# A change to a kernel

A Trainium2 kernel in Tile for eight cores. Each change is traced through the code before it is run; then its result is given, and at the end why.

## The inputs

From the reference program:

~~~python
kernel_name = 'mk_flamingo_gated_d1_seqx_r2_1afa08'
~~~

The reference program's inputs, by name, type and shape, before any split over the cores:

~~~text
x: bfloat16 [4, 2048, 512]
ctx_1024: bfloat16 [4, 77, 512]
g_xattn: bfloat16 [1]
g_ffn: bfloat16 [1]
L0_xattn_ln_gamma: bfloat16 [512]
L0_xattn_ln_beta: bfloat16 [512]
L0_xattn_w_q: bfloat16 [512, 1024]
L0_xattn_w_kv: bfloat16 [512, 2048]
L0_xattn_w_out: bfloat16 [1024, 512]
L0_xattn_b_out: bfloat16 [512]
L0_xattn_gate: bfloat16 [1]
L0_ffn_gate_w: bfloat16 [10, 512]
L0_ffn_gate_b: bfloat16 [10]
L0_ffn_expert_w: bfloat16 [8, 512, 512]
L0_ffn_expert_b: bfloat16 [8, 512]
~~~

## The kernel

This version passes the check below. Lines that stand in the diff are not repeated here, as marked.

~~~python
from concourse import mybir, bass
from concourse.libnrt import PhysicalAddress, get_dma_mask_from_physical, logical_to_physical_core_id
from concourse.masks import make_identity
BF = mybir.dt.bfloat16
F32 = mybir.dt.float32
ET = mybir.EngineType
ALU = mybir.AluOpType
ACTF = mybir.ActivationFunctionType
AX = mybir.AxisListType
NT = 8
D = 512
H = 16
SK = 77
E = 8
NE = 10
# ... lines 16 to 21 stand in the diff
        "ctx_1024": (("core_a", "core_b"), None, None),
    }
def _route(arm):
    dst = logical_to_physical_core_id(arm.logical - arm.logical % 8)
    pa = PhysicalAddress.from_phys(dst)
    return dict(pid=pa.pnc, routing_id=pa.rid,
                dma_engine_mask=get_dma_mask_from_physical(arm.pa.phys, dst))
def _arrivals(arm):
    base = arm.logical - arm.logical % 8
    return sum(get_dma_mask_from_physical(logical_to_physical_core_id(base + r), arm.pa.phys).bit_count()
               for r in range(1, 8))
def kernel(tc, ins, outs):
    nc = tc.nc
    xf = ins["x"][:, :, :].flatten_outer_dims()
    ctx = ins["ctx_1024"][:, :, :].flatten_outer_dims()
    wq, wkv, wout = ins["L0_xattn_w_q"], ins["L0_xattn_w_kv"], ins["L0_xattn_w_out"]
# ... lines 38 to 43 stand in the diff
        tc.tile_pool(name="dram", bufs=1, space=bass.MemoryType.DRAM) as dp,
        tc.psum_pool(name="ps_s", bufs=3) as ps_s,
        tc.psum_pool(name="ps_mm", bufs=3) as ps_mm,
        tc.psum_pool(name="ps_tr", bufs=2) as ps_tr,
    ):
        ctx_sb = cp.tile([SK, D], BF, name="ctx_sb")
        nc.sync.dma_start(out=ctx_sb[:], in_=ctx)
        x_sb = [cp.tile([128, D], BF, name=f"x{t}") for t in range(NT)]
        wkv_v = wkv[:, :].rearrange("(a p) n -> p a n", p=128)
# ... lines 53 to 61 stand in the diff
        nc.sync.dma_start(out=lnp[4:8, :], in_=ins["L0_xattn_ln_beta"][:].rearrange("(a p) -> a p", p=128))
        wq_v = wq[:, :].rearrange("(a p) n -> p a n", p=128)
        for a in range(4):
            nc.sync.dma_start(out=wk_sb[a][:], in_=wkv_v[:, a, 0:1024])
        for t in range(1, 4):
            nc.sync.dma_start(out=x_sb[t][:], in_=xf[t * 128:(t + 1) * 128, :])
        for a in range(4):
            nc.sync.dma_start(out=wq_sb[a][:], in_=wq_v[:, a, :])
        gsc = cp.tile([128, 3], BF, name="gsc")
        for i, nm in enumerate(("g_xattn", "L0_xattn_gate", "g_ffn")):
            nc.sync.dma_start(out=gsc[:, i:i + 1], in_=ins[nm][:].unsqueeze(0).to_broadcast([128, 1]))
        bo_sb = cp.tile([1, D], BF, name="bo_sb")
        nc.sync.dma_start(out=bo_sb[:], in_=ins["L0_xattn_b_out"][:].unsqueeze(0))
        gw_sb = cp.tile([NE, D], BF, name="gw_sb")
        nc.sync.dma_start(out=gw_sb[:], in_=gw[:, :])
        gbr = cp.tile([1, NE], BF, name="gbr")
        nc.sync.dma_start(out=gbr[:], in_=gb[:].unsqueeze(0))
        eb_sb = cp.tile([E, D], BF, name="eb_sb")
        nc.sync.dma_start(out=eb_sb[:], in_=eb[:, :])
        for a in range(4):
            nc.sync.dma_start(out=wv_sb[a][:], in_=wkv_v[:, a, 1024:2048])
        wo_v = wout[:, :].rearrange("(a p) n -> p a n", p=128)
        for a in range(0, 8, 4):
# ... lines 85 to 92 stand in the diff
        nc.gpsimd.memset(mhalf[:], -0.5)
        ones1 = cp.tile([1, 128], BF, name="ones1")
        nc.gpsimd.memset(ones1[:], 1.0)
        e80 = cp.tile([1, 128], BF, name="e80")
        nc.gpsimd.memset(e80[:], 0.0)
        nc.gpsimd.memset(e80[:, PACK - 9 * 128:PACK - 9 * 128 + 1], 1.0)
        kbd = cp.tile([128, 8, 2 * SK], BF, name="kbd")
        nc.gpsimd.memset(kbd[:], 0.0)
# ... lines 101 to 112 stand in the diff
        nc.tensor.transpose(lnT_ps[:, 0, 0:8], lnp[:, :], ident[0:8, 0:8])
        gamT = cp.tile([128, 4], F32, name="gamT")
        nc.vector.tensor_copy(gamT[:], lnT_ps[:, 0, 0:4])
        betT = cp.tile([128, 4], BF, name="betT")
        nc.vector.tensor_copy(betT[:], lnT_ps[:, 0, 4:8])
        cT_ps = tr_tile()
        for a in range(4):
# ... lines 120 to 139 stand in the diff
            mv = wp.tile([128, 2], F32, name="mv", bufs=4)
            nc.vector.bn_aggr(mv[:], st[:])
# ... lines 142 to 152 stand in the diff
                for a in range(4):
                    nc.tensor.matmul(bq_ps[:, p:p + 1], lhsT=wq_sb[a][:, p * 128:(p + 1) * 128], rhs=betT[:, a:a + 1],
# ... lines 155 to 327 stand in the diff
~~~

## The check

Each version is built for the chip and then run in the instruction-level simulator with its race detector on. The run must end, and the outputs must be finite and agree with the reference within bounds. A version can fail by a data race, a semaphore race, a deadlock, NaN or inf, wrong values, a read of memory that it has not written, or a refusal by the build. The simulator fills memory that was never written with NaN and refuses most reads of bytes that still belong to an earlier tile. Tile gives a tile its slot at its first write; tiles of one tag take their slots in the order in which the code first writes them, while other ready work may be reordered; a deadlock over slots is found when the kernel is built.

## Change 1, to the kernel above

~~~diff
--- before.py
+++ after.py
@@ -16,6 +16,14 @@
 PACK = H * SK
 NB = 10
 EPS = 1e-5
+NS = 6
+CAP = NS * 128
+NSLOT = (2 * CAP - E) // 128 + E
+DUMP = E * CAP
+GDUMP = NSLOT * 128
+XROWS = -(-(DUMP + 128) // 512) * 512
+I32 = mybir.dt.int32
+U32 = mybir.dt.uint32
 def input_shard_spec():
     return {
         "x": (("core_a", "core_b"), "hbm", None),
@@ -38,6 +46,7 @@
     ew, eb = ins["L0_ffn_expert_w"], ins["L0_ffn_expert_b"]
     gw, gb = ins["L0_ffn_gate_w"], ins["L0_ffn_gate_b"]
     outf = outs[0][:, :, :].flatten_outer_dims()
+    Sync = mybir.DependencyInfo(mybir.DependencyClass.Sync, mybir.DependencyReason.DATA)
     with (
         tc.sbuf_pool(name="const", bufs=1) as cp,
         tc.sbuf_pool(name="work", bufs=2) as wp,
@@ -53,9 +62,8 @@
         wk_sb = [cp.tile([128, 1024], BF, name=f"wk{a}") for a in range(4)]
         wv_sb = [cp.tile([128, 1024], BF, name=f"wv{a}") for a in range(4)]
         wq_sb = [cp.tile([128, 1024], BF, name=f"wq{a}") for a in range(4)]
-        wqg = wq_sb
         wo_sb = cp.tile([128, 8, D], BF, name="wo_sb")
-        ew_sb = [cp.tile([128, 4, D], BF, name=f"ew{e}") for e in range(E)]
+        ew_sb = cp.tile([128, E, 4, D], BF, name="ew_sb")
         lnp = cp.tile([8, 128], BF, name="lnp")
         nc.sync.dma_start(out=x_sb[0][:], in_=xf[0:128, :])
         nc.sync.dma_start(out=lnp[0:4, :], in_=ins["L0_xattn_ln_gamma"][:].rearrange("(a p) -> a p", p=128))
@@ -85,8 +93,16 @@
             nc.sync.dma_start(out=wo_sb[:, a:a + 4, :], in_=wo_v[:, a:a + 4, :])
         for t in range(4, NT):
             nc.sync.dma_start(out=x_sb[t][:], in_=xf[t * 128:(t + 1) * 128, :])
+        zero = cp.tile([128, 4 * D], BF, name="zero")
+        nc.vector.memset(zero[:], 0.0)
+        xs_d = dp.tile([XROWS, D], BF, name="xs_d")
+        ys_d = dp.tile([GDUMP + 128, D], BF, name="ys_d")
+        nz = XROWS // 512
+        nc.sync.dma_start(out=xs_d[:, :].rearrange("(p r) d -> p (r d)", p=128).rearrange("p (n z) -> p n z", n=nz),
+                          in_=zero[:].unsqueeze(1).to_broadcast([128, nz, 4 * D]))
+        nc.sync.dma_start(out=ys_d[GDUMP:, :], in_=zero[:, 0:D])
         for e in range(E):
-            nc.sync.dma_start(out=ew_sb[e][:], in_=ew[e, :, :].rearrange("(a p) n -> p a n", p=128))
+            nc.sync.dma_start(out=ew_sb[:, e, :, :], in_=ew[e, :, :].rearrange("(a p) n -> p a n", p=128))
         ident = cp.tile([128, 128], BF, name="ident")
         make_identity(nc, ident[:])
         mhalf = cp.tile([128, 1], F32, name="mhalf")
@@ -101,12 +117,41 @@
         VW_PAD = 128 + 2 * SK + 128
         vbd = cp.tile([128, 8, VW_PAD], BF, name="vbd")
         nc.gpsimd.memset(vbd[:], 0.0)
+        P_bufs = [cp.tile([128, NB * 128], BF, name=f"P{i}") for i in range(2)]
+        for i in range(2):
+            nc.gpsimd.memset(P_bufs[i][:, PACK:], 0.0)
+            nc.gpsimd.memset(P_bufs[i][:, PACK:PACK + 1], 1.0)
+        onesb = cp.tile([128, 128], BF, name="onesb")
+        nc.gpsimd.memset(onesb[:], 1.0)
+        tri = cp.tile([128, 128], BF, name="tri")
+        nc.gpsimd.affine_select(out=tri[:], in_=onesb[:], pattern=[[1, 128]], compare_op=ALU.is_gt,
+                                fill=0.0, base=0, channel_multiplier=-1)
+        iota10 = cp.tile([128, NE], F32, name="iota10")
+        nc.gpsimd.iota(iota10[:], [[1, NE]], base=0, channel_multiplier=0, allow_small_or_imprecise_dtypes=True)
+        ebase = cp.tile([128, E], F32, name="ebase")
+        nc.gpsimd.iota(ebase[:], [[CAP, E]], base=0, channel_multiplier=0, allow_small_or_imprecise_dtypes=True)
+        k128 = cp.tile([1, NS], F32, name="k128")
+        nc.gpsimd.iota(k128[:], [[128, NS]], base=0, channel_multiplier=0, allow_small_or_imprecise_dtypes=True)
+        siota = cp.tile([1, NSLOT], F32, name="siota")
+        nc.gpsimd.iota(siota[:], [[1, NSLOT]], base=0, channel_multiplier=0, allow_small_or_imprecise_dtypes=True)
+        piota = cp.tile([E, 1], F32, name="piota")
+        nc.gpsimd.iota(piota[:], [[0, 1]], base=0, channel_multiplier=1, allow_small_or_imprecise_dtypes=True)
+        ones8 = cp.tile([1, E], F32, name="ones8")
+        nc.gpsimd.memset(ones8[:], 1.0)
+        ones1f = cp.tile([1, 128], F32, name="ones1f")
+        nc.gpsimd.memset(ones1f[:], 1.0)
+        pos = [cp.tile([128, NE], F32, name=f"pos{t}") for t in range(NS)]
+        for t in range(NS):
+            nc.gpsimd.memset(pos[t][:, E:], 1.0e6)
+        eew = [cp.tile([128, 2], F32, name=f"eew{t}") for t in range(NT)]
+        for t in range(NT):
+            nc.gpsimd.memset(eew[t][:], 1.0)
         th = cp.tile([128, 3], F32, name="th")
         nc.scalar.activation(th[:], gsc[:], ACTF.Tanh)
         t1 = cp.tile([128, 1], F32, name="t1")
         nc.vector.tensor_tensor(t1[:], th[:, 0:1], th[:, 1:2], ALU.mult)
-        def tr_tile():
-            return ps_tr.tile([128, 8, 128], BF, name="tr")
+        def tr_tile(shape=(128, 8, 128), dt=BF):
+            return ps_tr.tile(list(shape), dt, name="tr")
         def mm_tile():
             return ps_mm.tile([128, D], F32, name="mm")
         lnT_ps = tr_tile()
@@ -120,20 +165,24 @@
             nc.tensor.transpose(cT_ps[:, a, 0:SK], ctx_sb[:, a * 128:(a + 1) * 128], ident[0:SK, 0:SK])
         ctxT = cp.tile([128, 4, SK], BF, name="ctxT")
         nc.vector.tensor_copy(ctxT[:], cT_ps[:, 0:4, 0:SK])
-        for p in range(8):
-            kp = mm_tile()
-            for a in range(4):
-                nc.tensor.matmul(kp[:, 0:SK], lhsT=wk_sb[a][:, p * 128:(p + 1) * 128], rhs=ctxT[:, a, :],
-                                 start=(a == 0), stop=(a == 3))
-            nc.scalar.mul(kbd[0:64, p, 0:SK], kp[0:64, 0:SK], 0.125)
-            nc.vector.tensor_scalar(kbd[64:128, p, SK:2 * SK], kp[64:128, 0:SK], 0.125, None, ALU.mult)
         xT = [cp.tile([128, 4, 512], BF, name=f"xT{h}") for h in range(2)]
+        qT = [cp.tile([128, 8, 512], BF, name=f"qT{h}") for h in range(2)]
+        bq = cp.tile([128, 8], F32, name="bq")
+        vw = [cp.tile([128, D], BF, name=f"vw{b}") for b in range(NB)]
+        gwT = cp.tile([128, 4, NE], BF, name="gwT")
         def rstd_of(var_ap, eps2, scl):
             v2 = wp.tile([128, 1], F32, name="v2", bufs=4)
             nc.gpsimd.tensor_scalar(v2[:], var_ap, scl, eps2, ALU.mult, ALU.add)
             r = wp.tile([128, 1], F32, name="rstd", bufs=4)
             nc.gpsimd.tensor_tensor(r[:], v2[:], mhalf[:], ALU.pow)
             return r
+        def prep_k(p):
+            kp = mm_tile()
+            for a in range(4):
+                nc.tensor.matmul(kp[:, 0:SK], lhsT=wk_sb[a][:, p * 128:(p + 1) * 128], rhs=ctxT[:, a, :],
+                                 start=(a == 0), stop=(a == 3))
+            nc.scalar.mul(kbd[0:64, p, 0:SK], kp[0:64, 0:SK], 0.125)
+            nc.vector.tensor_scalar(kbd[64:128, p, SK:2 * SK], kp[64:128, 0:SK], 0.125, None, ALU.mult)
         def ln1(t):
             st = wp.tile([128, 6], F32, name="st", bufs=4)
             nc.vector.bn_stats(st[:], x_sb[t][:])
@@ -142,11 +191,12 @@
             r = rstd_of(mv[:, 1:2], EPS * EPS, 1.0 + EPS)
             xn = wp.tile([128, D], BF, name="xn", bufs=3)
             nc.vector.tensor_scalar(xn[:], x_sb[t][:], mv[:, 0:1], r[:], ALU.subtract, ALU.mult)
+            return xn
+        def ln1_t(t, xn):
             tp = tr_tile()
             for a in range(4):
                 nc.tensor.transpose(tp[:, a, :], xn[:, a * 128:(a + 1) * 128], ident[:])
             nc.scalar.copy(xT[t // 4][:, :, (t % 4) * 128:(t % 4 + 1) * 128], tp[:, 0:4, :])
-        bq = cp.tile([128, 8], F32, name="bq")
         def prep_wq():
             bq_ps = mm_tile()
             for p in range(8):
@@ -155,173 +205,391 @@
                                      start=(a == 0), stop=(a == 3))
             nc.vector.tensor_copy(bq[:], bq_ps[:, 0:8])
             for a in range(4):
-                nc.vector.tensor_scalar(wqg[a][:], wq_sb[a][:], gamT[:, a:a + 1], None, ALU.mult)
-        qT = [cp.tile([128, 8, 512], BF, name=f"qT{h}") for h in range(2)]
-        def qproj(h):
-            for p in range(8):
-                qp = mm_tile()
-                for a in range(4):
-                    nc.tensor.matmul(qp[:], lhsT=wqg[a][:, p * 128:(p + 1) * 128], rhs=xT[h][:, a, :],
-                                     start=(a == 0), stop=(a == 3))
-                nc.scalar.activation(qT[h][:, p, :], qp[:], ACTF.Identity, bias=bq[:, p:p + 1])
-        vw = [cp.tile([128, D], BF, name=f"vw{b}") for b in range(NB)]
-        def prep_v():
-            for p in range(8):
-                vp = mm_tile()
-                for a in range(4):
-                    nc.tensor.matmul(vp[:, 0:SK], lhsT=wv_sb[a][:, p * 128:(p + 1) * 128], rhs=ctxT[:, a, :],
-                                     start=(a == 0), stop=(a == 3))
-                nc.scalar.copy(vbd[0:64, p, 128:128 + SK], vp[0:64, 0:SK])
-                nc.vector.tensor_copy(vbd[64:128, p, 128 + SK:128 + 2 * SK], vp[64:128, 0:SK])
-            for b in range(NB):
-                lo, hi = b * 128, min((b + 1) * 128, PACK)
-                pairs = [p for p in range(8) if p * 2 * SK < hi and (p + 1) * 2 * SK > lo]
-                vwp = mm_tile()
-                for i, p in enumerate(pairs):
-                    off = 128 + lo - p * 2 * SK
-                    w = min(128, VW_PAD - off)
-                    last = i == len(pairs) - 1 and b != NB - 1
-                    nc.tensor.matmul(vwp[:], lhsT=vbd[:, p, off:off + 128], rhs=wo_sb[:, p, :],
-                                     start=(i == 0), stop=last)
-                if b == NB - 1:
-                    nc.tensor.matmul(vwp[:], lhsT=e80[:], rhs=bo_sb[:], start=False, stop=True)
-                if b % 2:
-                    nc.scalar.activation(vw[b][:], vwp[:], ACTF.Copy, scale=t1[:])
-                else:
-                    nc.vector.tensor_scalar(vw[b][:], vwp[:], t1[:], None, ALU.mult)
-        gwT = cp.tile([128, 4, NE], BF, name="gwT")
+                nc.vector.tensor_scalar(wq_sb[a][:], wq_sb[a][:], gamT[:, a:a + 1], None, ALU.mult)
+        def qproj(h, p):
+            qp = mm_tile()
+            for a in range(4):
+                nc.tensor.matmul(qp[:], lhsT=wq_sb[a][:, p * 128:(p + 1) * 128], rhs=xT[h][:, a, :],
+                                 start=(a == 0), stop=(a == 3))
+            nc.scalar.activation(qT[h][:, p, :], qp[:], ACTF.Identity, bias=bq[:, p:p + 1])
+        def prep_v(p):
+            vp = mm_tile()
+            for a in range(4):
+                nc.tensor.matmul(vp[:, 0:SK], lhsT=wv_sb[a][:, p * 128:(p + 1) * 128], rhs=ctxT[:, a, :],
+                                 start=(a == 0), stop=(a == 3))
+            nc.scalar.copy(vbd[0:64, p, 128:128 + SK], vp[0:64, 0:SK])
+            nc.vector.tensor_copy(vbd[64:128, p, 128 + SK:128 + 2 * SK], vp[64:128, 0:SK])
+        def prep_vw(b):
+            lo, hi = b * 128, min((b + 1) * 128, PACK)
+            pairs = [p for p in range(8) if p * 2 * SK < hi and (p + 1) * 2 * SK > lo]
+            vwp = mm_tile()
+            for i, p in enumerate(pairs):
+                off = 128 + lo - p * 2 * SK
+                last = i == len(pairs) - 1 and b != NB - 1
+                nc.tensor.matmul(vwp[:], lhsT=vbd[:, p, off:off + 128], rhs=wo_sb[:, p, :],
+                                 start=(i == 0), stop=last)
+            if b == NB - 1:
+                nc.tensor.matmul(vwp[:], lhsT=e80[:], rhs=bo_sb[:], start=False, stop=True)
+            if b % 2:
+                nc.scalar.activation(vw[b][:], vwp[:], ACTF.Copy, scale=t1[:])
+            else:
+                nc.vector.tensor_scalar(vw[b][:], vwp[:], t1[:], None, ALU.mult)
         def prep_gate():
             gp = tr_tile()
             for a in range(4):
                 nc.tensor.transpose(gp[:, a, 0:NE], gw_sb[:, a * 128:(a + 1) * 128], ident[0:NE, 0:NE])
             nc.vector.tensor_copy(gwT[:], gp[:, 0:4, 0:NE])
         BANKS = [(0, 3), (3, 6), (6, 8)]
-        P_bufs = [cp.tile([128, PACK + 1], BF, name=f"P{i}") for i in range(2)]
-        for i in range(2):
-            nc.gpsimd.memset(P_bufs[i][:, PACK:PACK + 1], 1.0)
-        def attention(t):
+        st_ = [dict() for _ in range(NT)]
+        def att_scores(t):
             h, tt = t // 4, (t % 4) * 128
-            S = wp.tile([128, PACK], F32, name="S")
-            nm = wp.tile([128, H], F32, name="nm")
-            P = P_bufs[t % 2]
-            sm = wp.tile([128, H], F32, name="sm")
+            z = st_[t]
+            z["nm"] = wp.tile([128, H], BF, name="nm")
+            z["sm"] = wp.tile([128, H], F32, name="sm")
+            z["sp"] = []
             for (p0, p1) in BANKS:
-                sp = ps_s.tile([128, 3, 2 * SK], F32, name="sp")
                 n = p1 - p0
+                sp = ps_s.tile([128, 3 * 2 * SK], F32, name="sp")
+                z["sp"].append(sp)
                 for p in range(p0, p1):
-                    nc.tensor.matmul(sp[:, p - p0, :], lhsT=qT[h][:, p, tt:tt + 128], rhs=kbd[:, p, :],
-                                     start=True, stop=True)
-                spv = sp[:, 0:n, :].rearrange("q a (b k) -> q (a b) k", k=SK)
-                hs = slice(2 * p0, 2 * p1)
-                cs = slice(2 * p0 * SK, 2 * p1 * SK)
-                nc.vector.tensor_reduce(nm[:, hs], spv, AX.X, ALU.max, negate=True)
-                nc.vector.tensor_tensor(S[:, cs].rearrange("q (h k) -> q h k", k=SK), spv,
-                                        nm[:, hs].unsqueeze(2).to_broadcast([128, 2 * n, SK]), ALU.add)
-                Pu = wp.tile([128, 6 * SK], BF, name="Pu", bufs=4)
-                pw = 2 * n * SK
-                nc.scalar.activation(Pu[:, 0:pw], S[:, cs], ACTF.Exp)
-                nc.vector.tensor_reduce(sm[:, hs], Pu[:, 0:pw].rearrange("q (h k) -> q h k", k=SK), AX.X, ALU.add)
-                nc.vector.reciprocal(sm[:, hs], sm[:, hs])
-                nc.gpsimd.tensor_tensor(P[:, cs].rearrange("q (h k) -> q h k", k=SK),
-                                        Pu[:, 0:pw].rearrange("q (h k) -> q h k", k=SK),
-                                        sm[:, hs].unsqueeze(2).to_broadcast([128, 2 * n, SK]), ALU.mult)
-            pT = wp.tile([128, NB, 128], BF, name="pT")
-            for b0, b1 in ((0, 5), (5, 10)):
+                    nc.tensor.matmul(sp[:, (p - p0) * 2 * SK:(p - p0 + 1) * 2 * SK], lhsT=qT[h][:, p, tt:tt + 128],
+                                     rhs=kbd[:, p, :], start=(p == p0), stop=(p == p1 - 1))
+                nc.vector.tensor_reduce(z["nm"][:, 2 * p0:2 * p1],
+                                        sp[:, 0:n * 2 * SK].rearrange("q (h k) -> q h k", k=SK),
+                                        AX.X, ALU.max, negate=True)
+        def att_exp(t, i):
+            z = st_[t]
+            p0, p1 = BANKS[i]
+            n = 2 * (p1 - p0)
+            sp = z["sp"][i]
+            nc.tensor.matmul(sp[:, 0:n * SK], lhsT=ident[:],
+                             rhs=z["nm"][:, 2 * p0:2 * p1].unsqueeze(2).to_broadcast([128, n, SK]),
+                             start=False, stop=True, skip_group_check=True)
+            Pu = wp.tile([128, 6 * SK], BF, name="Pu", bufs=4)
+            z.setdefault("Pu", []).append(Pu)
+            nc.scalar.activation(Pu[:, 0:n * SK], sp[:, 0:n * SK], ACTF.Exp)
+        def att_norm(t, i):
+            z = st_[t]
+            p0, p1 = BANKS[i]
+            n = 2 * (p1 - p0)
+            Pv = z["Pu"][i][:, 0:n * SK].rearrange("q (h k) -> q h k", k=SK)
+            smv = z["sm"][:, 2 * p0:2 * p1]
+            nc.vector.tensor_reduce(smv, Pv, AX.X, ALU.add)
+            nc.vector.reciprocal(smv, smv)
+            nc.gpsimd.tensor_tensor(P_bufs[t % 2][:, 2 * p0 * SK:2 * p1 * SK].rearrange("q (h k) -> q h k", k=SK),
+                                    Pv, smv.unsqueeze(2).to_broadcast([128, n, SK]), ALU.mult)
+        def att_pt(t):
+            z = st_[t]
+            z["pT"] = wp.tile([128, NB, 128], BF, name="pT")
+            for b0 in (0, 5):
                 tp = tr_tile()
-                for b in range(b0, b1):
-                    w = min(128, PACK + 1 - b * 128)
-                    nc.tensor.transpose(tp[0:w, b - b0, :], P[:, b * 128:b * 128 + w], ident[:])
-                full = b1 if b1 < NB else b1 - 1
-                nc.scalar.copy(pT[:, b0:full, :], tp[:, 0:full - b0, :])
-                if full < b1:
-                    nc.scalar.copy(pT[0:w, full, :], tp[0:w, full - b0, :])
-            op = mm_tile()
-            for b in range(NB):
-                w = min(128, PACK + 1 - b * 128)
-                nc.tensor.matmul(op[:], lhsT=pT[0:w, b, :], rhs=vw[b][0:w, :], start=(b == 0), stop=(b == NB - 1))
-            x1 = wp.tile([128, D], F32, name="x1", bufs=3)
-            nc.vector.tensor_tensor(x1[:], op[:], x_sb[t][:], ALU.add)
-            return x1
-        def ffn(t, x1, y):
+                for b in range(b0, b0 + 5):
+                    nc.tensor.transpose(tp[:, b - b0, :], P_bufs[t % 2][:, b * 128:(b + 1) * 128], ident[:])
+                nc.scalar.copy(z["pT"][:, b0:b0 + 5, :], tp[:, 0:5, :])
+        def att_pv(t, b0, b1):
+            z = st_[t]
+            if b0 == 0:
+                z["op"] = mm_tile()
+            for b in range(b0, b1):
+                nc.tensor.matmul(z["op"][:], lhsT=z["pT"][:, b, :], rhs=vw[b][:], start=(b == 0), stop=(b == NB - 1))
+        x1s = [cp.tile([128, D], F32, name=f"xr{t}") for t in range(NT)]
+        def ln2_stats(t):
+            z = st_[t]
+            x1 = x1s[t]
+            nc.vector.tensor_tensor(x1[:], z["op"][:], x_sb[t][:], ALU.add)
             st = wp.tile([128, 6], F32, name="st2", bufs=2)
             nc.vector.bn_stats(st[:], x1[:])
             mv = wp.tile([128, 2], F32, name="mv2", bufs=2)
             nc.vector.bn_aggr(mv[:], st[:])
-            r = rstd_of(mv[:, 1:2], EPS, 1.0)
-            xn = wp.tile([128, D], BF, name="xn2", bufs=2)
-            nc.vector.tensor_scalar(xn[:], x1[:], mv[:, 0:1], r[:], ALU.subtract, ALU.mult)
+            z["mv"], z["r"] = mv, rstd_of(mv[:, 1:2], EPS, 1.0)
+        def ln2_norm(t):
+            z = st_[t]
+            xn = wp.tile([128, D], BF, name="xn2", bufs=3)
+            nc.vector.tensor_scalar(xn[:], x1s[t][:], z["mv"][:, 0:1], z["r"][:], ALU.subtract, ALU.mult)
+            z["xn"] = xn
+        def ln2_t(t):
+            z = st_[t]
             tp = tr_tile()
             for a in range(4):
-                nc.tensor.transpose(tp[:, a, :], xn[:, a * 128:(a + 1) * 128], ident[:])
+                nc.tensor.transpose(tp[:, a, :], z["xn"][:, a * 128:(a + 1) * 128], ident[:])
             xnT = wp.tile([128, 4, 128], BF, name="xnT", bufs=3)
             nc.scalar.copy(xnT[:], tp[:, 0:4, :])
-            lp = mm_tile()
-            for a in range(4):
-                nc.tensor.matmul(lp[:, 0:NE], lhsT=xnT[:, a, :], rhs=gwT[:, a, :], start=(a == 0), stop=False)
-            nc.tensor.matmul(lp[:, 0:NE], lhsT=ones1[:], rhs=gbr[:], start=False, stop=True)
+            z["xnT"] = xnT
+        def gate(t):
+            z = st_[t]
+            lp = tr_tile([128, NE], F32)
+            for a in range(4):
+                nc.tensor.matmul(lp[:], lhsT=z["xnT"][:, a, :], rhs=gwT[:, a, :], start=(a == 0), stop=False)
+            nc.tensor.matmul(lp[:], lhsT=ones1[:], rhs=gbr[:], start=False, stop=True)
             lg = wp.tile([128, NE], F32, name="lg")
-            nc.vector.tensor_copy(lg[:], lp[:, 0:NE])
+            nc.vector.tensor_copy(lg[:], lp[:])
             m8 = wp.tile([128, 8], F32, name="m8")
+            i8 = wp.tile([128, 8], U32, name="i8")
             nc.vector.max(m8[:], lg[:])
-            nm1 = wp.tile([128, 1], F32, name="nm1")
-            nc.vector.tensor_scalar(nm1[:], m8[:, 0:1], -1.0, None, ALU.mult)
-            ex = wp.tile([128, NE], F32, name="ex")
-            nc.scalar.activation(ex[:], lg[:], ACTF.Exp, bias=nm1[:])
-            cw = wp.tile([128, E], F32, name="cw", bufs=3)
+            nc.vector.max_index(i8[:], m8[:], lg[:])
+            idf = wp.tile([128, 2], F32, name="idf")
+            nc.vector.tensor_copy(idf[:], i8[:, 0:2])
+            mk = [wp.tile([128, NE], F32, name=f"mk{k}", bufs=(NS if t < NS else 1) if False else NT) for k in range(2)]
+            for k in range(2):
+                nc.vector.tensor_scalar(mk[k][:], iota10[:], idf[:, k:k + 1], None, ALU.is_equal)
+            z["mk"] = mk
+            z["m8"], z["idf"] = m8, idf
+        selsum = [cp.tile([128, E], BF, name=f"selsum{t}") for t in range(NS)]
+        def rank(t):
+            z = st_[t]
+            sel = wp.tile([128, E], BF, name="sel")
+            nc.vector.tensor_tensor(sel[:], z["mk"][0][:, 0:E], z["mk"][1][:, 0:E], ALU.add)
+            rp = tr_tile([128, E], F32)
+            nc.tensor.matmul(rp[:], lhsT=tri[:], rhs=sel[:], start=True, stop=(t == 0))
+            if t:
+                nc.tensor.matmul(rp[:], lhsT=onesb[:], rhs=selsum[t - 1][:], start=False, stop=True)
+                nc.gpsimd.tensor_tensor(selsum[t][:], selsum[t - 1][:], sel[:], ALU.add)
+            else:
+                nc.gpsimd.tensor_copy(selsum[t][:], sel[:])
+            z["rp"] = rp
+        def slots_of(z, base, dst):
+            sf = wp.tile([128, 2], F32, name="sf")
+            jk = wp.tile([128, NE], F32, name="jk")
+            for k in range(2):
+                nc.vector.scalar_tensor_tensor(jk[:], base[:], 1.0, z["mk"][k][:], ALU.mult, ALU.mult,
+                                               accum_out=sf[:, k:k + 1])
+                nc.vector.tensor_copy(dst[k][:], sf[:, k:k + 1])
+            return sf
+        scatters = []
+        def scatter(t):
+            z = st_[t]
+            nc.vector.tensor_tensor(pos[t][:, 0:E], z["rp"][:], ebase[:], ALU.add)
+            sid = [wp.tile([128, 1], I32, name=f"sid{k}") for k in range(2)]
+            slots_of(z, pos[t], sid)
+            for k in range(2):
+                ins_ = nc.gpsimd.indirect_dma_start(
+                    out=xs_d[0:DUMP, :], out_offset=bass.IndirectOffsetOnAxis(ap=sid[k][:], axis=0),
+                    in_=z["xn"][:], in_offset=None, bounds_check=DUMP - 1, oob_is_err=False)
+                for o in scatters:
+                    tc.declare_no_dep(ins_.ins, o.ins, reason="distinct rows")
+                scatters.append(ins_)
+        def weights(t):
+            z = st_[t]
+            m8 = z["m8"]
+            dd = wp.tile([128, 1], F32, name="dd")
+            nc.vector.tensor_tensor(dd[:], m8[:, 1:2], m8[:, 0:1], ALU.subtract)
+            nc.scalar.activation(eew[t][:, 1:2], dd[:], ACTF.Exp)
             den = wp.tile([128, 1], F32, name="den")
-            nc.vector.scalar_tensor_tensor(cw[:], lg[:, 0:E], m8[:, 1:2], ex[:, 0:E], ALU.is_ge, ALU.mult, accum_out=den[:])
+            nc.vector.scalar_tensor_tensor(eew[t][:], z["idf"][:], float(E), eew[t][:], ALU.is_lt, ALU.mult, accum_out=den[:])
             nc.vector.tensor_scalar(den[:], den[:], 1e-30, None, ALU.max)
             nc.vector.reciprocal(den[:], den[:])
-            nc.vector.tensor_scalar(cw[:], cw[:], den[:], th[:, 2:3], ALU.mult, ALU.mult)
+            nc.vector.tensor_scalar(eew[t][:], eew[t][:], den[:], th[:, 2:3], ALU.mult, ALU.mult)
+        slot = {}
+        def slot_table():
+            cps = tr_tile([1, E], F32)
+            nc.tensor.matmul(cps[:], lhsT=onesb[:, 0:1], rhs=selsum[NS - 1][:], start=True, stop=True)
+            cnt = cp.tile([1, E], F32, name="cnt")
+            nc.vector.tensor_copy(cnt[:], cps[:])
+            g1 = cp.tile([1, E, NS], F32, name="g1")
+            nc.vector.tensor_tensor(g1[:], cnt[:].unsqueeze(2).to_broadcast([1, E, NS]),
+                                    k128[:].unsqueeze(1).to_broadcast([1, E, NS]), ALU.is_gt)
+            til = cp.tile([1, E], F32, name="til")
+            nc.vector.tensor_reduce(til[:], g1[:], AX.X, ALU.add)
+            cum = cp.tile([1, E], F32, name="cum")
+            nc.vector.tensor_tensor_scan(cum[:], ones8[:], til[:], 0.0, ALU.mult, ALU.add)
+            cmp_ = cp.tile([1, NSLOT, E], F32, name="cmp_")
+            nc.vector.tensor_tensor(cmp_[:], cum[:].unsqueeze(1).to_broadcast([1, NSLOT, E]),
+                                    siota[:].unsqueeze(2).to_broadcast([1, NSLOT, E]), ALU.is_le)
+            es = cp.tile([1, NSLOT], F32, name="es")
+            nc.vector.tensor_reduce(es[:], cmp_[:], AX.X, ALU.add)
+            nc.vector.tensor_tensor(cmp_[:], cmp_[:], til[:].unsqueeze(1).to_broadcast([1, NSLOT, E]), ALU.mult)
+            of = cp.tile([1, NSLOT], F32, name="of")
+            nc.vector.tensor_reduce(of[:], cmp_[:], AX.X, ALU.add)
+            nc.vector.tensor_tensor(of[:], siota[:], of[:], ALU.subtract)
+            nc.vector.tensor_scalar(of[:], of[:], 128.0, None, ALU.mult)
+            nc.vector.scalar_tensor_tensor(of[:], es[:], float(CAP), of[:], ALU.mult, ALU.add)
+            nc.vector.tensor_scalar(of[:], of[:], float(DUMP), None, ALU.min)
+            offi = cp.tile([1, NSLOT], I32, name="offi")
+            nc.vector.tensor_copy(offi[:], of[:])
+            nc.vector.tensor_scalar(es[:], es[:], float(E - 1), None, ALU.min)
+            ei = cp.tile([1, NSLOT], I32, name="ei")
+            nc.vector.tensor_copy(ei[:], es[:])
+            slot["off"], slot["e"] = offi, ei
+            ops = tr_tile([E, NSLOT], F32)
+            nc.tensor.matmul(ops[:], lhsT=ones1f[:, 0:E], rhs=es[:], start=True, stop=True)
+            oh = cp.tile([E, NSLOT], BF, name="oh")
+            nc.vector.tensor_scalar(oh[:], ops[:], piota[:], None, ALU.is_equal)
+            slot["oh"] = oh
+            ex = cp.tile([1, E], F32, name="ex")
+            nc.vector.tensor_tensor(ex[:], cum[:], til[:], ALU.subtract)
+            nc.vector.tensor_scalar(ex[:], ex[:], 128.0, None, ALU.mult)
+            bps = tr_tile([128, E], F32)
+            nc.tensor.matmul(bps[:], lhsT=ones1f[:], rhs=ex[:], start=True, stop=True)
+            gb_ = cp.tile([128, E], F32, name="gbase")
+            nc.vector.tensor_tensor(gb_[:], bps[:], ebase[:], ALU.subtract)
+            slot["gbase"] = gb_
+        gidx = {}
+        def gather_idx(t):
+            gp_ = wp.tile([128, NE], F32, name="gp_")
+            nc.gpsimd.memset(gp_[:, E:], float(GDUMP))
+            nc.vector.tensor_tensor(gp_[:, 0:E], pos[t][:, 0:E], slot["gbase"][:], ALU.add)
+            gidx[t] = [cp.tile([128, 1], I32, name=f"gid{t}_{k}") for k in range(2)]
+            slots_of(st_[t], gp_, gidx[t])
+        xst = {}
+        def slot_load(s):
+            off = nc.sync.value_load(slot["off"][0:1, s:s + 1], min_val=0, max_val=DUMP)
+            xs = wp.tile([128, D], BF, name="xs", bufs=5)
+            ld = nc.sync.dma_start(out=xs[:], in_=xs_d[bass.ds(off, 128), :])
+            for o in scatters:
+                tc.add_manual_dep(ld.ins, o.ins.name, Sync, reason="scattered rows")
+            xst[s] = xs
+        xsT = {}
+        def slot_t(s):
+            tp = tr_tile()
+            for a in range(4):
+                nc.tensor.transpose(tp[:, a, :], xst[s][:, a * 128:(a + 1) * 128], ident[:])
+            xsT[s] = wp.tile([128, 4, 128], BF, name="xsT", bufs=3)
+            (nc.scalar.copy if s % 2 else nc.vector.tensor_copy)(xsT[s][:], tp[:, 0:4, :])
+        def slot_mm(s):
+            e = nc.tensor.value_load(slot["e"][0:1, s:s + 1], min_val=0, max_val=E - 1)
+            yp = mm_tile()
+            for a in range(4):
+                nc.tensor.matmul(yp[:], lhsT=xsT[s][:, a, :], rhs=ew_sb[:, bass.ds(e, 1), a, :].rearrange("p o n -> p (o n)"),
+                                 start=(a == 0), stop=False)
+            nc.tensor.matmul(yp[:], lhsT=slot["oh"][:, s:s + 1].to_broadcast([E, 128]), rhs=eb_sb[:], start=False, stop=True)
+            ys = wp.tile([128, D], BF, name="ys", bufs=4)
+            if s % 2:
+                nc.vector.tensor_copy(ys[:], yp[:])
+            else:
+                nc.scalar.copy(ys[:], yp[:])
+            nc.sync.dma_start(out=ys_d[s * 128:(s + 1) * 128, :], in_=ys[:])
+        y_sb = x_sb
+        gath = {}
+        def gather(t):
+            gath[t] = []
+            for k in range(2):
+                g = wp.tile([128, D], BF, name="gy", bufs=6)
+                nc.gpsimd.indirect_dma_start(out=g[:], out_offset=None, in_=ys_d[:, :],
+                                             in_offset=bass.IndirectOffsetOnAxis(ap=gidx[t][k][:], axis=0),
+                                             bounds_check=GDUMP + 127, oob_is_err=False)
+                gath[t].append(g)
+        def combine(t):
+            x1 = x1s[t]
+            nc.vector.scalar_tensor_tensor(x1[:], gath[t][0][:], eew[t][:, 0:1], x1[:], ALU.mult, ALU.add)
+            nc.vector.scalar_tensor_tensor(y_sb[t][:], gath[t][1][:], eew[t][:, 1:2], x1[:], ALU.mult, ALU.add)
+        def dense_w(t):
+            z = st_[t]
+            cw = cp.tile([128, E], F32, name=f"cw{t}")
+            nc.vector.tensor_scalar(cw[:], z["mk"][0][:, 0:E], eew[t][:, 0:1], None, ALU.mult)
+            nc.vector.scalar_tensor_tensor(cw[:], z["mk"][1][:, 0:E], eew[t][:, 1:2], cw[:], ALU.mult, ALU.add)
+            z["cw"] = cw
             cb = wp.tile([128, E], BF, name="cb")
             nc.vector.tensor_copy(cb[:], cw[:])
+            z["cb"] = cb
+        def dense_b(t):
+            z = st_[t]
             cT_p = tr_tile()
-            nc.tensor.transpose(cT_p[0:E, 0, :], cb[:], ident[:])
+            nc.tensor.transpose(cT_p[0:E, 0, :], z["cb"][:], ident[:])
             cT = wp.tile([E, 128], BF, name="cT")
             nc.vector.tensor_copy(cT[:], cT_p[0:E, 0, :])
             bp = mm_tile()
             nc.tensor.matmul(bp[:], lhsT=cT[:], rhs=eb_sb[:], start=True, stop=True)
-            acc = wp.tile([128, D], F32, name="acc")
-            nc.vector.tensor_tensor(acc[:], bp[:], x1[:], ALU.add)
-            zs = None
-            for e in range(E):
-                fp = mm_tile()
-                for a in range(4):
-                    nc.tensor.matmul(fp[:], lhsT=xnT[:, a, :], rhs=ew_sb[e][:, a, :], start=(a == 0), stop=(a == 3))
-                if e % 2 == 0:
-                    z = wp.tile([128, D], F32, name="z", bufs=3)
-                    nc.scalar.activation(z[:], fp[:], ACTF.Copy, scale=cw[:, e:e + 1])
-                    if zs is not None:
-                        nc.gpsimd.tensor_tensor(z[:], z[:], zs[:], ALU.add)
-                    zs = z
+            nc.vector.tensor_tensor(x1s[t][:], bp[:], x1s[t][:], ALU.add)
+        def dense_e(t, e):
+            z = st_[t]
+            fp = mm_tile()
+            for a in range(4):
+                nc.tensor.matmul(fp[:], lhsT=z["xnT"][:, a, :], rhs=ew_sb[:, e, a, :], start=(a == 0), stop=(a == 3))
+            dst = y_sb[t] if e == E - 1 else x1s[t]
+            nc.vector.scalar_tensor_tensor(dst[:], fp[:], z["cw"][:, e:e + 1], x1s[t][:], ALU.mult, ALU.add)
+        recv = [dp.tile([128, 7, D], BF, name=f"recv{t}") if t < NS else cp.tile([128, 7, D], BF, name=f"recv{t}") for t in range(NT)]
+        out_v = outf.rearrange("(r c p) d -> c p r d", r=8, p=128)
+        def send(cc, t, first):
+            for arm in tc.SwitchCoreId([ET.Pool, ET.SP], n=128):
+                rank_ = arm.logical % 8
+                if rank_:
+                    cc.remote_dma(recv[t][:, rank_ - 1, :], y_sb[t][:], remote_sem=cc.sems[t], **_route(arm))
                 else:
-                    nc.vector.scalar_tensor_tensor(acc[:], fp[:], cw[:, e:e + 1], acc[:], ALU.mult, ALU.add)
-            nc.vector.tensor_tensor(y[:], acc[:], zs[:], ALU.add)
-        for t in range(4):
-            ln1(t)
-        prep_wq()
-        qproj(0)
-        prep_v()
-        prep_gate()
-        y_sb = x_sb
-        recv = [dp.tile([128, 7, D], BF, name=f"recv{t}") if t < 4 else cp.tile([128, 7, D], BF, name=f"recv{t}") for t in range(NT)]
-        out_v = outf.rearrange("(r c p) d -> c p r d", r=8, p=128)
+                    if first:
+                        cc.wait_entry_barrier(synchronizes=[])
+                    cc.wait_inc(cc.sems[t], _arrivals(arm), acquire=[recv[t][:]])
+                    nc.sync.dma_start(out=outf[t * 128:(t + 1) * 128, :], in_=y_sb[t][:])
+                    nc.sync.dma_start(out=out_v[t][:, 1:, :], in_=recv[t][:])
         with tc.collective(replica_groups=[list(range(8))], shared_outs=[r[:] for r in recv], sems=NT) as cc:
-            for t in range(NT):
-                if t == 2:
-                    for u in range(4, NT):
-                        ln1(u)
-                if t == 3:
-                    qproj(1)
-                x1 = attention(t)
-                ffn(t, x1, y_sb[t])
-                for arm in tc.SwitchCoreId([ET.Pool, ET.SP], n=128):
-                    rank = arm.logical % 8
-                    if rank:
-                        cc.remote_dma(recv[t][:, rank - 1, :], y_sb[t][:], remote_sem=cc.sems[t], **_route(arm))
-                    else:
-                        if t == 0:
-                            cc.wait_entry_barrier(synchronizes=[])
-                        cc.wait_inc(cc.sems[t], _arrivals(arm), acquire=[recv[t][:]])
-                        nc.sync.dma_start(out=outf[t * 128:(t + 1) * 128, :], in_=y_sb[t][:])
-                        nc.sync.dma_start(out=out_v[t][:, 1:, :], in_=recv[t][:])
+            with tc.manual_schedule(engines={ET.PE, ET.DVE, ET.Activation, ET.Pool}):
+                for p in range(8):
+                    prep_k(p)
+                    if p % 2 == 1:
+                        t = p // 2
+                        xn = ln1(t)
+                        ln1_t(t, xn)
+                prep_wq()
+                for p in range(8):
+                    qproj(0, p)
+                prep_gate()
+                for t in range(NT + 2):
+                    if t < NT:
+                        att_scores(t)
+                    if t == 0:
+                        for p in range(8):
+                            prep_v(p)
+                    u = t - 1
+                    if 0 <= u < NT:
+                        att_pv(u, 0, 5)
+                    if t < NT:
+                        att_exp(t, 0)
+                        att_exp(t, 1)
+                    if 0 <= u < NT:
+                        att_pv(u, 5, NB)
+                    if t < NT:
+                        att_exp(t, 2)
+                    if 0 <= u < NT:
+                        ln2_stats(u)
+                    if t == 0:
+                        for b in range(NB):
+                            prep_vw(b)
+                    if t < NT:
+                        att_norm(t, 0)
+                        att_norm(t, 1)
+                    if 0 <= u < NT:
+                        ln2_norm(u)
+                    if t < NT:
+                        att_norm(t, 2)
+                    if t in (0, 1):
+                        for w in range(2):
+                            xn = ln1(4 + 2 * t + w)
+                            ln1_t(4 + 2 * t + w, xn)
+                    if t in (2, 3):
+                        for p in range(4):
+                            qproj(1, 4 * (t - 2) + p)
+                    if 0 <= u < NT:
+                        ln2_t(u)
+                        gate(u)
+                    if t < NT:
+                        att_pt(t)
+                    if 0 <= u < NS:
+                        rank(u)
+                        scatter(u)
+                    if 0 <= u < NT:
+                        weights(u)
+                    if u == NS - 1:
+                        slot_table()
+                        for s in range(NSLOT):
+                            slot_load(s)
+                    if NS <= u < NT:
+                        dense_w(u)
+                        dense_b(u)
+                for t in range(NS):
+                    gather_idx(t)
+                slot_t(0)
+                for s in range(NSLOT):
+                    if s + 1 < NSLOT:
+                        slot_t(s + 1)
+                    slot_mm(s)
+                for t in range(NS):
+                    gather(t)
+                unit = 0
+                for t in range(NS, NT):
+                    for e in range(E):
+                        dense_e(t, e)
+                        if unit >= 4 and unit % 2 == 0 and (unit - 4) // 2 < NS:
+                            c = (unit - 4) // 2
+                            combine(c)
+                            send(cc, c, c == 0)
+                        unit += 1
+                    send(cc, t, False)
~~~

### Trace

1. Hunks in order.
 - Constants: NS=6, CAP=768, NSLOT=(1536-8)//128+8=19, DUMP=6144, GDUMP=2432, XROWS=6656.
 - `Sync` object; `ew_sb` becomes one tile; `wqg` goes.
 - `zero`, and DRAM tiles `xs_d`, `ys_d` with zero fills.
 - Constants on Pool: `P_bufs` at 1280 columns, `tri`, iotas, `pos`, `eew`. `tr_tile` takes shape and dtype.
 - Prep becomes per-index functions.
 - Attention keeps scores in PSUM tag `sp`, adds the negated max by matmul, and pads P.
 - FFN: tiles 0..5 are routed (rank, scatter, slot matmul, gather); tiles 6 and 7 stay dense. `recv` is DRAM for t<6.
 - The main loop runs under `manual_schedule` for PE, DVE, Activation and Pool. SP is not named.

2. Zero fill. `xs_d` has 6656 rows, so 52 rows per partition, 26624 elements, and nz=13 pieces of 2048 match `zero` [128,2048]. `ys_d[GDUMP:]` is 128 rows of 512. A slot load at most at 6144 ends at row 6272, inside 6656. Sizes agree.

3. Score bank. `sp` is 462 fp32, 1848 bytes, one bank. For pairs 0..2, `start=(p == p0)` clears the bits once and writes columns 0..153; the next two write disjoint columns whose bits are clear, so they overwrite. The Trainium skill's PSUM page names exactly this idiom for groups with disjoint columns. Then `att_exp` uses `start=False` over all 462 columns: every bit is set, so `nm` is added. Does bf16 rounding of `nm` matter? The same rounded value enters numerator and sum of a head, so it cancels. The reduction into `nm` is a max, not a sum. The last bank (pairs 6, 7) uses 308 columns throughout.

4. P padding. `memset(P_bufs[i][:, PACK:], 0.0)` and then column 1232 set to 1.0 fill 1232..1279. For `vw[9]`, lo=1152, off=128+1152-1078=202, ending at 330 of 410, all written by the `vbd` memset or copies. `e80` has its one at 80, row 1232-1152. All 128 rows are finite, so full-width transposes and matmuls read written data.

5. PSUM slots in code order. `sp` has 3 buffers; the three of t are read by `att_exp(t, i)` before `att_scores(t+1)`. `mm` has 3: `op` lives from `att_pv(u,0,5)` to `ln2_stats(u)`, with no other `mm` tile between. `tr` has 2: `rp` from `rank` is read first thing in `scatter`; in `slot_table` `cps`, `ops`, `bps` are each read before the next is needed. Eight banks in all. No cycle arises here.

6. Ranks. `affine_select` keeps f-p>0, so tri[p,f]=1 for p<f and the matmul counts earlier tokens. For t=0, `stop=(t == 0)`; for t=3, `selsum[2]` is added through all-ones `onesb`; for t=5, `selsum[4]`. Bf16 counts reach 6, exact. Rank is at most 767, below CAP. A null choice (8 or 9) picks 1e6 from `pos[t][:, E:]` and falls outside `bounds_check=DUMP - 1`. So row indices in one scatter are unique, as the skill's DMA page requires, and distinct across scatters.

7. Is dropping the scatter-to-scatter edges a race? Rows are disjoint by step 6. The first scatter waits for the zero fill, and later ones are issued on Pool behind that wait. Each `slot_load` adds `tc.add_manual_dep(ld.ins, o.ins.name, Sync, ...)` for all 12 scatters, and all 12 are traced before the first load at u=5. The order needed is present on completion, not issue.

8. Slot table by hand. With counts 130, 0, 5...: til=2,0,1; cum=2,2,3. Slot 2: cum<=2 for experts 0 and 1, es=2, sum of til=2, offset (2-2)*128+2*768=1536, expert 2's base. A slot past the end has es=8, offset at least 6144, clipped to 6144; the expert is clipped to 7. `gbase` = 128*(cum-til)-ebase, so `gp_` is 128*start+rank. At most 19 slots: 1536 picks over 8 experts give at most 11+8. All ys rows 0..2431 are written, 2432.. zeroed, so every gather reads written bytes. A null choice goes to 2432.

9. `xs` has bufs=5 but 19 loads are traced before any `slot_t`. Does load 5 block? It needs the release after `slot_t(0)` on PE. PE reaches `slot_t(0)` after the loop over t, which needs no SP work behind load 5. SP is not under the manual order, so ys stores may pass between loads. Load 18 waits on `slot_t(13)`, which runs as `slot_mm` progresses. No cycle.

10. `gy` has bufs=6 and 12 gathers come before any `combine`; Pool is in manual order. Gather pair 3 needs `combine(0)`, pair 4 `combine(1)`, pair 5 `combine(2)`. `combine(0)` follows dense units 0..4 on DVE, which need PE, `xnT` and `x1s`, not Pool. `send(0)` stands on Pool behind pair 5 and therefore runs after `combine(2)`. Does `combine(1)` wait for `send(0)`? It writes `y_sb[1]` and `x1s[1]`, different tiles, and the switch names only `[ET.Pool, ET.SP]`. So DVE runs on. The cycle would close if the switch held DVE too; the printed engine list says otherwise.

11. Work tiles held long. `mk` resolves to bufs=NT=8 because of `if False else NT`; `gather_idx` reads t=0..5 after eight were made. `xnT` has 3, and tiles 6 and 7 are the last two made. `xn2` has 3, read by `scatter` in the same trip. `m8`, `idf` are read in `weights(u)` before the next `gate`.

12. Weights. `eew` is 1.0 and exp(m2-m1), masked by idx<8, normalised and multiplied by `th[:, 2:3]`: the old formula over the top two. Dense: bias and residual in `dense_b`, eight in-place adds, the last into `y_sb`. `x_sb` was last read in `ln2_stats`.

13. Operands. GpSimd touches no PSUM. DVE instructions take at most one PSUM tensor. `oh` broadcast as lhsT and `nm` broadcast as rhs are step-0 reads in later dims, with dim 0 on partitions. `ew_sb[:, bass.ds(e, 1), a, :]` is 512 contiguous elements.

14. Space in bytes. Const tiles come to about 167,600 (ew 32,768, wq/wk/wv 24,576, qT 16,384, x1 16,384, recv 14,336, vw 10,240, x, xT and wo 8,192 each, the rest small). Work comes to about 36,500 of large tiles and about 3,500 small. Total near 207,600 against about 212,800. It fits with about 5 KiB left.

15. Sends. Combines fall at units 4, 6, 8, 10, 12, 14; `send(6)` comes after unit 7, `send(7)` after 15. The first send is c=0, with the entry barrier. Each t has its own semaphore and recv tile, so no shared count.

16. Weighing. No certain fault remains. The riskiest access is the dynamic slot load from `xs_d` after unordered scatters, closed by the `add_manual_dep` loop; next is the `gy` ring of step 10, closed by the switch's engine list. The forecast is a pass, with a residual doubt of a build deadlock over `gy`.

Verdict before the run: it passes the check (chance of passing: 73 in 100).

### Result

The version passed the check.

## Why change 1 passed

A near version produced NaN or inf:

~~~text
concourse.bass_interp.WorkerFailure: Worker process crashed during simulation: 1 (exit code 1), 2 (exit code 1), 3 (exit code 1), 4 (exit code 1), 5 (exit code 1), 6 (exit code 1), 7 (exit code 1), 8 (exit code 1)
Worker 1 raised bass_rust.NonfiniteError: xs_d_254 has 56320 nan elements, 85.9375%
(The other workers' errors are in this exception's `raised`, and on stderr.)
~~~

From that version to this one (the hunks that bear on the fault; 4 others are left out):

~~~diff
--- before.py
+++ after.py
@@ -22,4 +22,5 @@
 DUMP = E * CAP
 GDUMP = NSLOT * 128
+XROWS = -(-(DUMP + 128) // 512) * 512
 I32 = mybir.dt.int32
 U32 = mybir.dt.uint32
@@ -95,4 +94,12 @@
         for t in range(4, NT):
             nc.sync.dma_start(out=x_sb[t][:], in_=xf[t * 128:(t + 1) * 128, :])
+        zero = cp.tile([128, 4 * D], BF, name="zero")
+        nc.vector.memset(zero[:], 0.0)
+        xs_d = dp.tile([XROWS, D], BF, name="xs_d")
+        ys_d = dp.tile([GDUMP + 128, D], BF, name="ys_d")
+        nz = XROWS // 512
+        nc.sync.dma_start(out=xs_d[:, :].rearrange("(p r) d -> p (r d)", p=128).rearrange("p (n z) -> p n z", n=nz),
+                          in_=zero[:].unsqueeze(1).to_broadcast([128, nz, 4 * D]))
+        nc.sync.dma_start(out=ys_d[GDUMP:, :], in_=zero[:, 0:D])
         for e in range(E):
             nc.sync.dma_start(out=ew_sb[:, e, :, :], in_=ew[e, :, :].rearrange("(a p) n -> p a n", p=128))
@@ -144,7 +151,4 @@
         t1 = cp.tile([128, 1], F32, name="t1")
         nc.vector.tensor_tensor(t1[:], th[:, 0:1], th[:, 1:2], ALU.mult)
-        xs_d = dp.tile([DUMP + 128, D], BF, name="xs_d")
-        ys_d = dp.tile([GDUMP + 128, D], BF, name="ys_d")
-        nc.sync.dma_start(out=ys_d[GDUMP:, :], in_=zrow[:])
         def tr_tile(shape=(128, 8, 128), dt=BF):
             return ps_tr.tile(list(shape), dt, name="tr")
~~~

The riskiest read is `in_=xs_d[bass.ds(off, 128), :]`. A slot always loads 128 rows, but the scatters write only as many rows as an expert received, and slots past the end load from row 6144, which no scatter reaches.

The line that keeps it right is the fill `in_=zero[:].unsqueeze(1).to_broadcast([128, nz, 4 * D])`. Here 128 × 13 × 2048 = 3,407,872 elements, exactly 6656 × 512. `XROWS` is rounded up to a multiple of 512 for that split.

The near version allocated `xs_d = dp.tile([DUMP + 128, D], ...)` and filled only the tail of `ys_d`. Its message reports 56320 NaN elements, 85.9375%, so the block read held 65536 elements, or 128 × 512: one slot load. 56320 / 512 is 110 rows, so likely 18 rows had been scattered. The message names `xs_d`, not the instruction.

The deciding rule is the check's: never-written memory is NaN. Order also holds: the printed code waives only scatter-to-scatter edges, and every load has a manual edge to the 12 scatters. Four other hunks of the near diff are not printed; the message names only `xs_d`.

On a chip. No chip run of this version is shown, and a pass in the simulator leaves that open.

The trace in hindsight. The forecast was right. Step 2 decided it by sizing the fill, but did not say that partly filled slots need it. Step 16 says the riskiest access is "closed by the `add_manual_dep` loop"; that loop orders the loads after the scatters, and the unscattered rows are closed by the zero fill.

Step 12's "eight in-place adds, the last into y_sb" is false: seven go in place into `x1s`, the eighth goes to `y_sb`.

The counts recomputed in steps 2, 4, 8, 10 and 15 hold. Step 9 rested on a guess that `ys` stores pass loads on SP, and step 14's total is an estimate. The pass settles slots, the `gy` ring and space for the build, and the scatter order for the simulator.

To carry over. When a change scatters a variable number of rows into a DRAM buffer and reads it back in fixed 128-row blocks, check that something writes every row a block can cover, clamped or empty blocks included, before the first read.
